# A change to a kernel

A Trainium2 kernel in raw Bass. Each change is traced through the code before it is run; then its result is given, and at the end why.

## The kernel

This version passes the check below. Parts that the changes do not touch are left out, as marked.

~~~python
from contextlib import ExitStack
import concourse.bass as bass
from concourse import mybir
ALU = mybir.AluOpType
ACT = mybir.ActivationFunctionType
F32 = mybir.dt.float32
BF16 = mybir.dt.bfloat16
I32 = mybir.dt.int32
AX_X = mybir.AxisListType.X
ds = bass.ds
P = 128
UNROLL = 4
COPIES = UNROLL
def build_gnn(nc, x, src, dst, edge_type, edge_weight, rel, msg_w, msg_b, upd_w, upd_b, gate_w, gate_b, out):
    N, C = x.shape
    H = C // 2
    E = src.shape[0]
    R = rel.shape[0]
    NB = -(-N // P)
    NBX = NB + 1
    LAST = N - (NB - 1) * P
    ER = max(d for d in range(1, P + 1) if E % d == 0)
    EC = E // ER
    T = -(-((E + NB * (P - 1)) // P) // (2 * UNROLL)) * 2 * UNROLL
    G = T // UNROLL
    PAIRS = G // 2
    RT = max(d for d in range(1, P + 1) if R % d == 0)
    RK = R // RT
    W0 = H + 2
    W1 = C + 2
    ROWS = -(-(N + P) // P) * P
    EPS = 1e-5
    B4 = 4
    CB = C // B4
    NCUM = NBX + 3
    ACT_FROM = NB - NB // 3 + 1
    FB = 5
    assert EC % FB == 0 and C == 2 * P
    rec_dram = nc.dram_tensor("edge_records", [E + P, 4], F32).ap()
    sum_dram = nc.dram_tensor("source_sums", [COPIES * ROWS, W0], F32).ap()
    h_dram = nc.dram_tensor("scaled_nodes", [NB * P, W1], F32).ap()
    r_dram = nc.dram_tensor("gated_relations", [R, W1], F32).ap()
    x_halves = x.rearrange("n (h c) -> (n h) c", h=2)
    with ExitStack() as ctx:
        def sb(name, shape, dt):
            return ctx.enter_context(nc.sbuf_tensor(name, shape, dt))
        def sem(name):
            return ctx.enter_context(nc.semaphore(name))
        bank = [ctx.enter_context(nc.psum_tensor(f"bank{k}", [P, 512], F32)) for k in range(8)]
        nodes = sb("nodes", [P, NBX * C], F32)
        acc0 = sb("acc0", [P, NBX * W0], F32)
        acc1 = sb("acc1", [P, NBX * W1], F32)
        records = sb("records", [P, T * 4], F32)
        tile_base = sb("tile_base", [P, T], F32)
        node_col = sb("node_col", [1, T], I32)
        acc0_col = sb("acc0_col", [1, T], I32)
        acc1_col = sb("acc1_col", [1, T], I32)
        tile_offset = sb("tile_offset", [1, T], I32)
        iota_free = sb("iota_free", [P, P], F32)
        iota_part = sb("iota_part", [P, 1], F32)
        spare = sb("spare", [P, COPIES], F32)
        ident = sb("ident", [P, P], F32)
        earlier = sb("earlier", [P, P], F32)
        later = sb("later", [P, P], F32)
        ones = sb("ones", [P, P], F32)
        ones_bf = sb("ones_bf", [P, 1], BF16)
        dst_scale = sb("dst_scale", [P, NB], F32)
        upd_t = sb("upd_t", [P, 2 * C], F32)
        both_t = sb("both_t", [P, 2 * C], F32)
        msg_bias = sb("msg_bias", [P, C], F32)
# ... lines 71 to 106 left out
        hg = [ring[:, q * UNROLL * W1:(q + 1) * UNROLL * W1] for q in range(2)]
        rg = [ring[:, (2 + q) * UNROLL * W1:(3 + q) * UNROLL * W1] for q in range(2)]
# ... lines 109 to 113 left out
        onehot = [sb(f"onehot{q}", [P, UNROLL * P], BF16) for q in range(2)]
        onehot_w = [sb(f"onehot_w{q}", [P, UNROLL * P], F32) for q in range(2)]
        local = [sb(f"local{q}", [P, UNROLL], F32) for q in range(2)]
        not_neg = sb("not_neg", [P, UNROLL], F32)
        valid = sb("valid", [P, UNROLL], F32)
        src_rel = [sb(f"src_rel{q}", [P, UNROLL], F32) for q in range(2)]
        src_key = [sb(f"src_key{q}", [P, UNROLL], F32) for q in range(2)]
        n_earlier = sb("n_earlier", [P, UNROLL], F32)
        first_rel = sb("first_rel", [P, UNROLL], F32)
        gather_idx = [sb(f"gather_idx{q}", [P, UNROLL], I32) for q in range(2)]
        type_idx = [sb(f"type_idx{q}", [P, UNROLL], I32) for q in range(2)]
        scatter_idx = [sb(f"scatter_idx{q}", [P, UNROLL], I32) for q in range(2)]
        product = [sb(f"product{q}", [P, UNROLL * W1], F32) for q in range(2)]
        assert RK <= UNROLL
        rel_sb, rel_out = product[0][:, 0:RK * C], product[1][:, 0:RK * W1]
        sums4 = [ring[:, q * COPIES * W0:(q + 1) * COPIES * W0] for q in range(2)]
        sums = sb("sums", [P, W0], F32)
        y_node = [sb(f"y_node{q}", [P, C], F32) for q in range(2)]
        deg_dst = sb("deg_dst", [P, NB], F32)
        rdeg_dst = sb("rdeg_dst", [P, NB], F32)
        root_dst = sb("root_dst", [P, NB], F32)
        under_root = [sb(f"under_root{q}", [P, 2], F32) for q in range(2)]
# ... lines 136 to 154 left out
        const_iota = sem("const_iota")
# ... lines 156 to 179 left out
        rec_in = sem("rec_in")
# ... lines 181 to 198 left out
        summed = sem("summed")
        acc0_added = sem("acc0_added")
# ... lines 201 to 213 left out
        x1_ready = sem("x1_ready")
        deg_dst_ready = sem("deg_dst_ready")
        root_dst_ready = sem("root_dst_ready")
        dst_scale_ready = sem("dst_scale_ready")
        h_built = sem("h_built")
        h_stored = [sem(f"h_stored{q}") for q in range(2)]
        acc1_zero = sem("acc1_zero")
        idx1_ready = sem("idx1_ready")
        rows_gathered = [sem(f"rows_gathered{q}") for q in range(2)]
        local1_ready = sem("local1_ready")
        onehot1_ready = sem("onehot1_ready")
        product_ready = sem("product_ready")
        summed1 = sem("summed1")
        acc1_added = sem("acc1_added")
        staged_ready = sem("staged_ready")
        turned_done = sem("turned_done")
        turned_copied = sem("turned_copied")
        linear_done = sem("linear_done")
        x_bias_ready = sem("x_bias_ready")
# ... lines 233 to 241 left out
        out_built = sem("out_built")
        out_stored = [sem(f"out_stored{q}") for q in range(2)]
        def tiles(ap, n):
            return ap.rearrange("p (s c) -> p s c", s=n)
        def columns(engine, table, i, q, most):
            _, values = nc.values_load_multi_w_load_instructions(
                table[0:1, ds(i * (2 * UNROLL) + q * UNROLL, UNROLL)], engines=(engine,), min_val=0, max_val=most,
                skip_runtime_bounds_check_because="the table holds block numbers from 0 to NB times a row's width")
            return values
        block = ctx.enter_context(nc.Block())
        @block.sync
        def _(sp):
            def as_rows(a):
                return a.rearrange("(p c) -> p c", p=ER)
            sp.dma_start(dst_i, as_rows(dst)).then_inc(dst_in, 16)
            sp.dma_start(next_dst[0:ER - 1, :], as_rows(dst)[1:ER, 0:1], allow_slow_non_contiguous=True).then_inc(dst_in, 16)
            sp.dma_start(src_i, as_rows(src)).then_inc(edges_in, 16)
            sp.dma_start(wgt_f, as_rows(edge_weight)).then_inc(edges_in, 16)
            sp.dma_start(typ_i, as_rows(edge_type)).then_inc(edges_in, 16)
            sp.dma_start(tiles(nodes[:, 0:(NB - 1) * C], NB - 1),
                         x[0:(NB - 1) * P, :].rearrange("(b p) c -> p b c", p=P)).then_inc(x_in, 16)
            sp.wait_ge(tail_zero, 1)
            sp.dma_start(nodes[0:LAST, (NB - 1) * C:NB * C], x[(NB - 1) * P:N, :]).then_inc(x_tail_in, 16)
            sp.wait_ge(acc0_zero, 1)
            for k in range(COPIES):
                sp.dma_start(sum_dram[k * ROWS:(k + 1) * ROWS, :].rearrange("(p r) c -> p (r c)", p=P),
                             acc0[:, 0:ROWS // P * W0]).then_inc(zeroed, 16)
            sp.wait_ge(tables_ready, 3)
            sp.wait_ge(rec_ready, 1)
            with sp.Fori(0, PAIRS) as i:
                for s in range(2 * UNROLL):
                    off = sp.value_load(tile_offset[0:1, ds(i * (2 * UNROLL) + s, 1)], min_val=0, max_val=E)
                    sp.dma_start(records[:, ds(i * (8 * UNROLL) + 4 * s, 4)],
                                 rec_dram[ds(off, P), :]).then_inc(rec_in, 16)
                sp.wait_ge(rec_in, i * (32 * UNROLL) + 32 * UNROLL)
                sp.sem_inc(wait_holder, 1)
            sp.wait_ge(rel_ready, 1)
            sp.dma_start(r_dram.rearrange("(k p) c -> p k c", p=RT), tiles(rel_out[0:RT, :], RK)).then_inc(rel_stored, 16)
            for s in range(UNROLL):
                sp.wait_ge(added[s], G * 16)
            sp.wait_ge(summed, G + 2)
            def load_sums(b, q):
                sp.dma_start(tiles(sums4[q], COPIES), sum_dram.rearrange("(k r) c -> r k c", k=COPIES)[ds(b * P, P)]
                             ).then_inc(sums_in[q], 16)
            def store_h(b, q, n):
                sp.wait_ge(h_built, n + 2)
                sp.dma_start(h_dram[ds(b * P, P), :], h_rows[q]).then_inc(h_stored[q], 16)
            load_sums(0, 0)
            load_sums(1, 1)
            with sp.Fori(0, (NB - 1) // 2 - 1) as i:
                for q in range(2):
                    sp.wait_ge(block_summed, i * 2 + (q + 1))
                    load_sums(i * 2 + (q + 2), q)
                    store_h(i * 2 + q, q, i * 2 + (q + 1))
            sp.wait_ge(block_summed, NB - 2)
            load_sums(NB - 1, 0)
            store_h(NB - 3, 0, NB - 2)
            store_h(NB - 2, 1, NB - 1)
            store_h(NB - 1, 0, NB)
            def store_out(b, q, n, rows=P):
                sp.wait_ge(out_built, n)
                sp.dma_start(out[ds(b * P, rows), :], y_out[q][0:rows, :]).then_inc(out_stored[q], 16)
            with sp.Fori(0, (NB - 1) // 2) as i:
                for q in range(2):
                    store_out(i * 2 + q, q, i * 2 + (q + 1))
            store_out(NB - 1, 0, NB, LAST)
            sp.wait_ge(out_stored[0], 16 * ((NB + 1) // 2))
            sp.wait_ge(out_stored[1], 16 * (NB // 2))
        @block.gpsimd
        def _(pool):
            pool.iota(iota_free[:, :], pattern=[[1, P]], base=0, channel_multiplier=0,
                      allow_small_or_imprecise_dtypes=True).then_inc(const_iota, 1)
            pool.iota(iota_part[:, :], pattern=[[1, 1]], base=0, channel_multiplier=1,
                      allow_small_or_imprecise_dtypes=True).then_inc(const_iota, 1)
            pool.iota(spare[:, :], pattern=[[ROWS, COPIES]], base=N, channel_multiplier=1,
                      allow_small_or_imprecise_dtypes=True).then_inc(const_iota, 1)
            pool.iota(limits[:, :], pattern=[[P, NBX + 1]], base=0, channel_multiplier=0,
                      allow_small_or_imprecise_dtypes=True).then_inc(const_iota, 1)
            pool.iota(iota_t, pattern=[[1, T]], base=0, channel_multiplier=0,
                      allow_small_or_imprecise_dtypes=True).then_inc(const_iota, 1)
            pool.iota(odd[:, :], pattern=[[2, NB]], base=-1, channel_multiplier=0,
                      allow_small_or_imprecise_dtypes=True).then_inc(const_iota, 1)
            pool.memset(nodes[:, (NB - 1) * C:NBX * C], 0.0).then_inc(tail_zero, 1)
            pool.memset(pad_rec[:, 0:1], float(2 * NBX * P)).then_inc(const_iota, 1)
            pool.memset(pad_rec[:, 1:4], 0.0).then_inc(const_iota, 1)
            pool.wait_ge(const_iota, 8)
            pool.dma_start(rec_dram[E:E + P, :], pad_rec[:, :]).then_inc(pad_stored, 16)
            rec_fields = rec4.rearrange("p (c f) -> p f c", f=4)
            pool.wait_ge(dst_in, 32)
            pool.tensor_copy(rec_fields[:, 0, :], dst_i).then_inc(rec_built, 1)
            pool.wait_ge(edges_in, 48)
            pool.tensor_copy(rec_fields[:, 1, :], src_i).then_inc(rec_built, 1)
            pool.tensor_copy(rec_fields[:, 2, :], wgt_f).then_inc(rec_built, 1)
            pool.tensor_copy(rec_fields[:, 3, :], typ_i).then_inc(rec_built, 1)
            pool.memset(acc0[:, :], 0.0).then_inc(acc0_zero, 1)
# ... lines 337 to 342 left out
            with pool.Else():
                pool.wait_ge(pos_ready, 1)
                with pool.Fori(0, EC // FB) as j:
                    pool.tensor_copy(fb_idx[0:ER, :], pos_i[:, ds(j * FB, FB)]).then_inc(fb_copied, 1)
                    pool.tensor_copy(fb_rec[0:ER, :], rec4[:, ds(j * (4 * FB), 4 * FB)]).then_inc(fb_copied, 1)
                    pool.wait_ge(fb_copied, j * 2 + 2)
                    pool.sem_inc(wait_holder, 1)
                    for s in range(FB):
                        pool.indirect_dma_start(rec_dram[0:E, :], bass.IndirectOffsetOnAxis(ap=fb_idx[0:ER, s:s + 1], axis=0),
                                                fb_rec[0:ER, 4 * s:4 * s + 4], None).then_inc(rec_stored, 16)
                    pool.wait_ge(rec_stored, j * (16 * FB) + 16 * FB)
                    pool.sem_inc(wait_holder, 1)
            pool.wait_ge(pad_stored, 16)
            pool.sem_inc(rec_ready, 1)
            def may_gather(n):
                pool.wait_ge(idx_ready, n)
                pool.wait_ge(summed, n)
                pool.sem_inc(wait_holder, 1)
            def gather(s, q):
                pool.indirect_dma_start(xg[q][:, s * H:(s + 1) * H], None, x_halves,
                                        bass.IndirectOffsetOnAxis(ap=gather_idx[q][:, s:s + 1], axis=0)
                                        ).then_inc(x_gathered[q], 16)
            def may_add(n):
                pool.wait_ge(scatter_idx_ready, n)
                pool.wait_ge(degree_ready, n)
                pool.wait_ge(combined_copied, n)
                pool.sem_inc(wait_holder, 1)
            def add_rows(s, q, n, first=False):
                if not first:
                    pool.wait_ge(added[s], (n - 1) * 16)
                    pool.sem_inc(wait_holder, 1)
                pool.indirect_dma_start(sum_dram, bass.IndirectOffsetOnAxis(ap=scatter_idx[q][:, s:s + 1], axis=0),
                                        combined[q][:, s * W0:(s + 1) * W0], None,
                                        compute_op=ALU.add).then_inc(added[s], 16)
            def gathers_and_adds(n, q, first=False):
                may_gather(n + 1)
                gather(0, 1 - q)
                may_add(n)
                for s in range(UNROLL):
                    if s:
                        gather(s, 1 - q)
                    add_rows(s, q, n, first)
# ... lines 385 to 387 left out
            pool.wait_ge(zeroed, 16 * COPIES)
            gathers_and_adds(1, 0, first=True)
            with pool.Fori(1, PAIRS) as i:
                gathers_and_adds(i * 2, 1)
                gathers_and_adds(i * 2 + 1, 0)
            may_add(G)
            for s in range(UNROLL):
                add_rows(s, 1, G)
            pool.wait_ge(rel_stored, 16)
            pool.wait_ge(h_stored[0], 16 * ((NB + 1) // 2))
            pool.wait_ge(h_stored[1], 16 * (NB // 2))
            with pool.Fori(0, PAIRS) as i:
                for q in range(2):
                    n = i * 2 + (q + 1)
                    pool.wait_ge(idx1_ready, n)
                    pool.wait_ge(product_ready, n)
                    pool.sem_inc(wait_holder, 1)
                    for s in range(UNROLL):
                        pool.indirect_dma_start(hg[q][:, s * W1:(s + 1) * W1], None, h_dram,
                                                bass.IndirectOffsetOnAxis(ap=gather_idx[q][:, s:s + 1], axis=0)
                                                ).then_inc(rows_gathered[q], 16)
                        pool.indirect_dma_start(rg[q][:, s * W1:(s + 1) * W1], None, r_dram,
                                                bass.IndirectOffsetOnAxis(ap=type_idx[q][:, s:s + 1], axis=0)
                                                ).then_inc(rows_gathered[q], 16)
            def add_bias(b, q, n):
                pool.wait_ge(bias_added, n)
                pool.sem_inc(wait_holder, 1)
                pool.tensor_tensor(x_bias[q], nodes[:, ds(b * C, C)], upd_bias[:, :], ALU.add).then_inc(x_bias_ready, 1)
            pool.wait_ge(product_ready, G + 2)
            with pool.Fori(0, (NB - 1) // 2) as i:
                for q in range(2):
                    add_bias(i * 2 + q, q, i * 2 + (q + 1))
            add_bias(NB - 1, 0, NB)
        @block.scalar
        def _(act):
            def blocks(w):
                return [[w[0], w[1], w[2], w[3]], [w[1], w[0], w[3], w[2]],
                        [w[2], w[3], w[0], w[1]], [w[3], w[2], w[1], w[0]]]
            for m, w in enumerate((msg_w, upd_w)):
                for o, line in enumerate(blocks(w)):
                    for c, piece in enumerate(line):
                        p0, c0 = (o % 2) * CB, (2 * m + o // 2) * C + c * CB
                        act.dma_start(w_nat[p0:p0 + CB, c0:c0 + CB], piece).then_inc(weights_in, 16)
            act.dma_start(tiles(rel_sb[0:RT, :], RK), rel.rearrange("(k p) c -> p k c", p=RT)).then_inc(weights_in, 16)
            act.dma_start(gate_wb[:, :], gate_w.broadcast_to([P, C])).then_inc(weights_in, 16)
            act.dma_start(gate_bb[:, :], gate_b.rearrange("(a b) -> a b", b=1).broadcast_to([P, 1])).then_inc(weights_in, 16)
            act.dma_start(bias_raw[:, :], upd_b.rearrange("(a b) c -> a (b c)", a=1).broadcast_to([P, C])
                          ).then_inc(weights_in, 16)
            act.dma_start(bias_col[:, :], msg_b.rearrange("(k b) c -> (b c) k", k=2), allow_slow_non_contiguous=True).then_inc(weights_in, 16)
            act.wait_ge(counted, 1)
            act.wait_ge(const_iota, 8)
            for n, b in enumerate(range(ACT_FROM, NB)):
                act.activation(junk_bf, block_bf, ACT.Sign, bias=odd[0:ER, b:b + 1], scale=-2.0,
                               accum_out=cum_act[0:ER, b:b + 1]).then_inc(counted_act, 1)
                act.wait_ge(counted_act, n + 1)
            def rec_col(i, q, f):
                return records[:, ds(i * (8 * UNROLL) + 4 * UNROLL * q, 4 * UNROLL)].rearrange(
                    "p (s f) -> p s f", f=4)[:, :, f]
            def indices(i, q, peel):
                act.wait_ge(rec_in, i * (32 * UNROLL) + 32 * UNROLL)
                if not peel:
                    act.wait_ge(x_gathered[q], i * (16 * UNROLL))
                act.activation(gather_idx[q][:, :], rec_col(i, q, 1), ACT.Copy, scale=2.0, bias=1.0).then_inc(idx_ready, 1)
            def copies(i, q, peel):
                n = i * 2 + (q + 1)
                act.wait_ge(spread_done, n)
                act.copy(spread_sb, bank[2][:, :]).then_inc(spread_copied, 1)
                act.wait_ge(combined_done, n)
                if not peel:
                    for s in range(UNROLL):
                        act.wait_ge(added[s], (n - 2) * 16)
                act.copy(tiles(combined[q], UNROLL)[:, :, 0:H], tiles(bank[3][:, :], UNROLL)).then_inc(combined_copied, 1)
            indices(0, 0, True)
            indices(0, 1, True)
            copies(0, 0, True)
            indices(1, 0, False)
            copies(0, 1, True)
            act.wait_ge(gate_lin, RK + 1)
            act.activation(gate[0:RT, :], gate_z[0:RT, :], ACT.Sigmoid, bias=gate_bb[0:RT, :]).then_inc(gate_ready, 1)
            with act.Fori(1, PAIRS - 1) as i:
                indices(i, 1, False)
# ... lines 469 to 483 left out
            for k in range(2):
                act.wait_ge(folded, 3 + k)
                act.copy(both_t[:, k * C:(k + 1) * C], bank[6 + k][:, 0:C]).then_inc(fold_ready, 1)
            act.wait_ge(folded, 5)
            act.copy(msg_bias[:, :], bank[5][:, 0:C]).then_inc(fold_ready, 1)
            act.sem_inc(h_built, 2)
            act.wait_ge(rel_stored, 16)
            act.wait_ge(deg_dst_ready, 1)
            act.activation(root_dst[:, :], deg_dst[:, :], ACT.Sqrt).then_inc(root_dst_ready, 1)
            def node_roots(q, n):
                act.wait_ge(eps_added, n)
                act.activation(roots[q][:, :], under_root[q][:, :], ACT.Sqrt).then_inc(roots_ready, 1)
            def scaled_rows(b, q, n, i):
                act.wait_ge(x1_ready, n)
                if i is not None:
                    act.wait_ge(h_stored[q], i * 16)
                act.mul(h_rows[q][:, 0:C], nodes[:, ds(b * C, C)], rroots[q][:, 0:1])
                act.copy(h_rows[q][:, C:C + 2], rroots[q][:, :]).then_inc(h_built, 1)
            node_roots(0, 1)
            node_roots(1, 2)
            scaled_rows(0, 0, 1, None)
            node_roots(0, 3)
            scaled_rows(1, 1, 2, None)
            with act.Fori(1, (NB - 1) // 2) as i:
                for q in range(2):
                    node_roots(1 - q, i * 2 + (q + 2))
                    scaled_rows(i * 2 + q, q, i * 2 + (q + 1), i)
            scaled_rows(NB - 1, 0, NB, (NB - 1) // 2)
            def indices1(i, q, peel):
                if not peel:
                    act.wait_ge(rows_gathered[q], i * (32 * UNROLL))
                act.copy(gather_idx[q][:, :], rec_col(i, q, 1))
                act.copy(type_idx[q][:, :], rec_col(i, q, 3)).then_inc(idx1_ready, 1)
            for q in range(2):
                indices1(0, q, True)
            with act.Fori(1, PAIRS) as i:
                for q in range(2):
                    indices1(i, q, False)
            def stage(b, q):
                act.copy(staged[q][:, 0:C], nodes[:, ds(b * C, C)])
                act.copy(staged[q][:, C:2 * C], acc1[:, ds(b * W1, C)]).then_inc(staged_ready, 1)
            def copy_turned(q, n):
                act.wait_ge(turned_done, n)
                act.copy(turned[q][:, :], bank[q][:, :]).then_inc(turned_copied, 1)
            def root(q, n):
                act.wait_ge(eps1_added, n)
                act.activation(roots[q][:, 1:2], under_root[q][:, 1:2], ACT.Sqrt).then_inc(std_ready, 1)
            act.wait_ge(acc1_added, UNROLL * (G + 1))
            stage(0, 0)
            stage(1, 1)
# ... lines 534 to 546 left out
        def _(dve):
            count = [0]
            def link(ins):
                count[0] += 1
                ins.then_inc(prep, 1)
                dve.wait_ge(prep, count[0])
# ... lines 553 to 556 left out
            link(dve.tensor_scalar(work_a.bitcast(I32), dst_i, P.bit_length() - 1, None, ALU.arith_shift_right))
            dve.tensor_copy(block_bf, work_a.bitcast(I32)).then_inc(counted, 1)
            link(dve.tensor_scalar(next_dst[0:ER - 1, :], next_dst[0:ER - 1, :], P.bit_length() - 1, None,
                                   ALU.arith_shift_right))
# ... lines 561 to 566 left out
            dve.tensor_tensor(cum[0:ER, NBX + 1:NBX + 2], cum[0:ER, NBX + 1:NBX + 2],
                              cum[0:ER, NBX + 2:NBX + 3], ALU.add).then_inc(disorder_counted, 1)
            link(dve.memset(cum[0:ER, NB:NB + 2], float(EC)))
            for b in range(1, ACT_FROM):
                dve.tensor_scalar(work_a.bitcast(BF16)[:, 0:EC], block_bf, float(b), 0.0, ALU.is_lt, ALU.add,
                                  accum_out=cum[0:ER, b:b + 1]).then_inc(counted, 1)
                dve.wait_ge(counted, b + 1)
                if b == 2:
                    dve.wait_ge(prep_pe, 1)
                    dve.tensor_copy(disorder[:, :], bank[4][0:1, 2:3]).then_inc(disorder_set, 1)
                    dve.wait_ge(const_iota, 8)
                    dve.tensor_scalar(ident[:, :], iota_free[:, :], iota_part[:, :], None, ALU.is_equal).then_inc(const_done, 1)
                    dve.tensor_scalar(earlier[:, :], iota_free[:, :], iota_part[:, :], None, ALU.is_lt).then_inc(const_done, 1)
                    dve.tensor_scalar(later[:, :], iota_free[:, :], iota_part[:, :], None, ALU.is_gt).then_inc(const_done, 1)
            dve.wait_ge(counted_act, NB - ACT_FROM)
            link(dve.tensor_scalar(cum[0:ER, ACT_FROM:NB], cum_act[0:ER, ACT_FROM:NB], float(EC), 0.5, ALU.add, ALU.mult))
            dve.tensor_tensor(bucket[0:ER, :], cum[0:ER, 1:NBX + 1], cum[0:ER, 0:NBX], ALU.subtract).then_inc(counted, 1)
            dve.wait_ge(prep_pe, 2)
            link(dve.tensor_copy(starts[0:NBX, 0:2], bank[4][0:NBX, 0:2]))
            link(dve.tensor_tensor(starts[0:NBX, 2:3], starts[0:NBX, 1:2], starts[0:NBX, 0:1], ALU.subtract))
# ... lines 587 to 599 left out
            dve.scalar_tensor_tensor(out=in_block, in0=iota_t[0:NBX, :], scalar=starts[0:NBX, 4:5], in1=below_next,
                                     op0=ALU.is_ge, op1=ALU.mult).then_inc(table_sel, 1)
            dve.wait_ge(prep_pe, 4)
            TH = T // 2
# ... lines 604 to 640 left out
            def field(i, q, f):
                return records[:, ds(i * (8 * UNROLL) + 4 * UNROLL * q, 4 * UNROLL)].rearrange(
                    "p (s f) -> p s f", f=4)[:, :, f]
            def bcast(ap):
                return ap.unsqueeze(2).broadcast_to([P, UNROLL, P])
            def every(ap):
                return ap.unsqueeze(1).broadcast_to([P, UNROLL, P])
# ... lines 648 to 669 left out
            def equal_sources(q, n):
                dve.wait_ge(keys_spread, n)
                dve.tensor_tensor(tiles(same, UNROLL), tiles(bank[q][:, :], UNROLL), bcast(src_key[q][:, :]),
                                  ALU.is_equal).then_inc(same_ready, 1)
# ... lines 674 to 690 left out
            def add_sums(i, q, n):
                cols = columns(mybir.EngineType.DVE, acc0_col, i, q, NB * W0)
                dve.wait_ge(summed, n + 2)
                for s in range(UNROLL):
                    here = acc0[:, ds(cols[s], H + 1)]
                    dve.wait_ge(acc0_added, n * UNROLL + s)
                    dve.tensor_tensor(here, here, bank[4 + s // 2][:, (s % 2) * C:(s % 2) * C + H + 1],
                                      ALU.add).then_inc(acc0_added, 1)
# ... lines 699 to 743 left out
            def mean_and_var(q, n, y_sem, stats_sem, var_sem, eps_sem):
                dve.bn_stats(stats[:, :], y_node[q][:, :]).then_inc(stats_sem, 1)
                dve.wait_ge(stats_sem, n)
                dve.sem_inc(wait_holder, 1)
                dve.bn_aggr(mean_var[q][:, :], stats[:, :]).then_inc(var_sem, 1)
                dve.wait_ge(var_sem, n)
                dve.tensor_scalar(under_root[q][:, 1:2], mean_var[q][:, 1:2], EPS, None, ALU.add).then_inc(eps_sem, 1)
            def residual0(b, q, n, i):
# ... lines 752 to 756 left out
                dve.scalar_tensor_tensor(out=y_node[q][:, H:C], in0=acc0[:, ds(b * W0, H)], scalar=rdeg_dst[:, ds(b, 1)],
                                         in1=nodes[:, ds(b * C + H, H)], op0=ALU.mult, op1=ALU.add).then_inc(y_ready, 1)
                dve.wait_ge(deg_src_ready, n)
                dve.reciprocal(rdeg_src[:, :], under_root[q][:, 0:1]).then_inc(rdeg_ready, 1)
                dve.wait_ge(rdeg_ready, n)
                dve.scalar_tensor_tensor(out=y_node[q][:, 0:H], in0=sums[:, 0:H], scalar=rdeg_src[:, 0:1],
                                         in1=nodes[:, ds(b * C, H)], op0=ALU.mult, op1=ALU.add).then_inc(y_ready, 1)
                dve.wait_ge(y_ready, n * 2)
                mean_and_var(q, n, y_ready, stats_ready, var_ready, eps_added)
            def normalise0(b, q, n):
                dve.wait_ge(roots_ready, n)
                dve.wait_ge(h_built, n)
                dve.reciprocal(rroots[q][:, :], roots[q][:, :]).then_inc(rroots_ready, 1)
                dve.wait_ge(rroots_ready, n)
                dve.tensor_scalar(nodes[:, ds(b * C, C)], y_node[q][:, :], mean_var[q][:, 0:1], rroots[q][:, 1:2],
                                  ALU.subtract, ALU.mult).then_inc(x1_ready, 1)
            residual0(0, 0, 1, 0)
            with dve.Fori(0, (NB - 1) // 2) as i:
# ... lines 775 to 777 left out
                normalise0(i * 2 + 1, 1, i * 2 + 2)
            normalise0(NB - 1, 0, NB)
            dve.wait_ge(acc1_zero, 1)
            def onehots(i, q):
                n = i * 2 + (q + 1)
                dve.tensor_tensor(local[q][:, :], field(i, q, 0),
                                  tile_base[:, ds(i * (2 * UNROLL) + q * UNROLL, UNROLL)],
                                  ALU.subtract).then_inc(local1_ready, 1)
                dve.wait_ge(local1_ready, n)
                dve.wait_ge(summed1, n)
                dve.tensor_tensor(tiles(onehot_w[q][:, :], UNROLL), every(iota_free[:, :]), bcast(local[q][:, :]),
                                  ALU.is_equal).then_inc(onehot1_ready, 1)
            def products(i, q):
                dve.wait_ge(rows_gathered[q], i * (32 * UNROLL) + 32 * UNROLL)
                dve.tensor_tensor(product[q][:, :], hg[q], rg[q], ALU.mult).then_inc(product_ready, 1)
            def add_sums1(i, q):
                n = i * 2 + (q + 1)
                cols = columns(mybir.EngineType.DVE, acc1_col, i, q, NB * W1)
                dve.wait_ge(summed1, n + 2)
                for s in range(UNROLL):
                    here = acc1[:, ds(cols[s], C + 1)]
                    dve.wait_ge(acc1_added, n * UNROLL + s)
                    dve.tensor_tensor(here, here, bank[4 * q + s][:, 0:C + 1], ALU.add).then_inc(acc1_added, 1)
            dve.sem_inc(product_ready, 2)
            dve.sem_inc(acc1_added, UNROLL)
            onehots(0, 0)
            onehots(0, 1)
            products(0, 0)
            products(0, 1)
            add_sums1(0, 0)
            onehots(1, 0)
            with dve.Fori(1, PAIRS - 1) as i:
                products(i, 0)
                add_sums1(i - 1, 1)
                onehots(i, 1)
                products(i, 1)
                add_sums1(i, 0)
                onehots(i + 1, 0)
            products(PAIRS - 1, 0)
            add_sums1(PAIRS - 2, 1)
            onehots(PAIRS - 1, 1)
            products(PAIRS - 1, 1)
            add_sums1(PAIRS - 1, 0)
            add_sums1(PAIRS - 1, 1)
            def residual1(b, q, n):
                dve.wait_ge(linear_done, n)
                dve.scalar_tensor_tensor(out=agg_part, in0=msg_bias[:, :], scalar=acc1[:, ds(b * W1 + C, 1)],
                                         in1=bank[4 + q][:, 0:C], op0=ALU.mult, op1=ALU.add).then_inc(agg_ready, 1)
                dve.wait_ge(agg_ready, n)
                dve.scalar_tensor_tensor(out=y_node[q][:, :], in0=agg_part, scalar=dst_scale[:, ds(b, 1)],
                                         in1=bank[2 + q][:, 0:C], op0=ALU.mult, op1=ALU.add).then_inc(linear_taken, 1)
                dve.wait_ge(linear_taken, n + 2)
                dve.wait_ge(x_bias_ready, n)
                dve.tensor_tensor(y_node[q][:, :], y_node[q][:, :], x_bias[q], ALU.add).then_inc(bias_added, 1)
                dve.wait_ge(bias_added, n + 2)
                mean_and_var(q, n, bias_added, stats1_ready, var1_ready, eps1_added)
            def normalise1(q, n, i):
                dve.wait_ge(std_ready, n)
                dve.reciprocal(rroots[q][:, 1:2], roots[q][:, 1:2]).then_inc(rstd_ready, 1)
                dve.wait_ge(rstd_ready, n)
                if i is not None:
                    dve.wait_ge(out_stored[q], i * 16)
                dve.tensor_scalar(y_out[q], y_node[q][:, :], mean_var[q][:, 0:1], rroots[q][:, 1:2],
                                  ALU.subtract, ALU.mult).then_inc(out_built, 1)
            dve.sem_inc(bias_added, 2)
            dve.sem_inc(linear_taken, 2)
# ... lines 844 to 856 left out
        def _(pe):
# ... lines 858 to 870 left out
            TH = T // 2
# ... lines 872 to 884 left out
            def spread_keys(q, n):
                pe.wait_ge(key_ready, n)
                for s in range(UNROLL):
                    mm = pe.matmul(bank[q][:, s * P:(s + 1) * P], src_key[q][:, s:s + 1].broadcast_to([P, P]),
                                   ident[:, :], start=True, stop=True)
                mm.then_inc(keys_spread, 1)
            def edges0(i, last=False):
                for q in range(2):
# ... lines 893 to 903 left out
                    for s in range(UNROLL):
                        mm = pe.matmul(bank[3][:, s * P:(s + 1) * P], spread_sb[:, s * P:(s + 1) * P],
                                       nodes[:, ds(cols[s], H)], start=True, stop=True)
                    mm.then_inc(combined_done, 1)
                    pe.wait_ge(x_gathered[q], i * (16 * UNROLL) + 16 * UNROLL)
                    pe.wait_ge(acc0_added, n * UNROLL)
                    for s in range(UNROLL):
                        c0 = (s % 2) * C
                        pe.matmul(bank[4 + s // 2][:, c0:c0 + H], onehot_w[q][:, s * P:(s + 1) * P],
                                  xg[q][:, s * H:(s + 1) * H], start=True, stop=True)
                        mm = pe.matmul(bank[4 + s // 2][:, c0 + H:c0 + H + 1], onehot[q][:, s * P:(s + 1) * P],
                                       ones_bf[:, :], start=True, stop=True)
                    mm.then_inc(summed, 1)
            spread_keys(0, 1)
            with pe.Fori(0, PAIRS - 1) as i:
                edges0(i)
            edges0(PAIRS - 1, last=True)
            pe.wait_ge(acc0_added, UNROLL * (G + 1))
            pe.wait_ge(negated, 6)
            for k in range(2):
                for o in range(2):
                    mm = pe.transpose(bank[6 + k][:, o * P:(o + 1) * P],
                                      w_nat[:, (2 + o) * C + k * P:(2 + o) * C + (k + 1) * P], ident[:, :])
                mm.then_inc(folded, 1)
            pe.wait_ge(fold_ready, 2)
            for k in range(2):
                for o in range(2):
                    mm = pe.matmul(bank[6 + k][:, 0:C], w_nat[:, o * C + k * P:o * C + (k + 1) * P],
                                   upd_t[:, o * C:(o + 1) * C], start=(o == 0), stop=(o == 1))
                mm.then_inc(folded, 1)
            for o in range(2):
                mm = pe.matmul(bank[5][:, 0:C], bias_col[:, o:o + 1].broadcast_to([P, P]),
                               upd_t[:, o * C:(o + 1) * C], start=(o == 0), stop=(o == 1))
            mm.then_inc(folded, 1)
            pe.wait_ge(fold_ready, 5)
            pe.sem_inc(summed1, 2)
            with pe.Fori(0, PAIRS) as i:
                for q in range(2):
                    n = i * 2 + (q + 1)
                    pe.wait_ge(onehot1_ready, n)
                    pe.wait_ge(product_ready, n + 2)
                    pe.wait_ge(acc1_added, n * UNROLL)
                    for s in range(UNROLL):
                        mm = pe.matmul(bank[4 * q + s][:, 0:C + 1], onehot_w[q][:, s * P:(s + 1) * P],
                                       product[q][:, s * W1:s * W1 + C + 1], start=True, stop=True)
                    mm.then_inc(summed1, 1)
            def turn(q, n):
                pe.wait_ge(staged_ready, n)
                for k in range(4):
                    mm = pe.transpose(bank[q][:, k * P:(k + 1) * P], staged[q][:, k * P:(k + 1) * P], ident[:, :])
                mm.then_inc(turned_done, 1)
            def node_products(q, n):
                pe.wait_ge(turned_copied, n)
                pe.wait_ge(linear_taken, n)
                for m, w in enumerate((upd_t, both_t)):
                    for k in range(2):
                        mm = pe.matmul(bank[2 + 2 * m + q][:, 0:C], turned[q][:, (2 * m + k) * P:(2 * m + k + 1) * P],
                                       w[:, k * C:(k + 1) * C], start=(k == 0), stop=(k == 1))
                mm.then_inc(linear_done, 1)
            pe.wait_ge(acc1_added, UNROLL * (G + 1))
            turn(0, 1)
            with pe.Fori(0, (NB - 1) // 2) as i:
# ... lines 966 to 969 left out
_INS = ['x', 'src', 'dst', 'edge_type_500', 'edge_weight', 'L1_gnn_relation_emb', 'L1_gnn_msg_w', 'L1_gnn_msg_b',
        'L1_gnn_upd_w', 'L1_gnn_upd_b', 'L1_gnn_gate_w', 'L1_gnn_gate_b']
def kernel(**inputs):
# ... lines 973 to 978 left out
    for name in _INS:
        a = _np.ascontiguousarray(inputs[name])
        arrays[f"in_{name}_dram"] = a
        args.append(nc.dram_tensor(f"in_{name}_dram", a.shape, _mybir.dt.from_np(a.dtype), kind="ExternalInput").ap())
    shape = tuple(inputs['x'].shape)
    args.append(nc.dram_tensor("out_0_dram", shape, _mybir.dt.float32, kind="ExternalOutput").ap())
# ... lines 985 to 988 left out
~~~

## The check

Each version is built for the chip and then run in the instruction-level simulator with its race detector on. The run must end, and the outputs must be finite and agree with the reference within bounds. A version can fail by a data race, a semaphore race, a deadlock, NaN or inf, wrong values, a read of memory that it has not written, or a refusal by the build. The simulator fills memory that was never written with NaN and refuses most reads of bytes that still belong to an earlier tile.

## Change 1, to the kernel above

~~~diff
--- before.py
+++ after.py
@@ -10,6 +10,7 @@
 ds = bass.ds
 P = 128
 UNROLL = 4
+BY_DMA = UNROLL - 1
 COPIES = UNROLL
 def build_gnn(nc, x, src, dst, edge_type, edge_weight, rel, msg_w, msg_b, upd_w, upd_b, gate_w, gate_b, out):
     N, C = x.shape
@@ -52,12 +53,17 @@
         acc1 = sb("acc1", [P, NBX * W1], F32)
         records = sb("records", [P, T * 4], F32)
         tile_base = sb("tile_base", [P, T], F32)
-        node_col = sb("node_col", [1, T], I32)
-        acc0_col = sb("acc0_col", [1, T], I32)
+        tables0 = sb("tables0", [P, 3 * T], I32)
+        tile_offset = tables0[0:1, 0:T]
+        node_col = tables0[0:1, T:2 * T]
+        acc0_col = tables0[0:1, 2 * T:3 * T]
         acc1_col = sb("acc1_col", [1, T], I32)
-        tile_offset = sb("tile_offset", [1, T], I32)
+        rel_rest = tables0.bitcast(F32)[0:RT, 0:RK * W1]
+        rel_part = [tables0.bitcast(BF16)[0:RT, (2 + k) * RK * W1:(3 + k) * RK * W1] for k in range(3)]
+        assert 5 * RK * W1 <= 2 * 3 * T
         iota_free = sb("iota_free", [P, P], F32)
         iota_part = sb("iota_part", [P, 1], F32)
+        iota_type = sb("iota_type", [P, RK], F32)
         spare = sb("spare", [P, COPIES], F32)
         ident = sb("ident", [P, P], F32)
         earlier = sb("earlier", [P, P], F32)
@@ -122,7 +128,11 @@
         first_rel = sb("first_rel", [P, UNROLL], F32)
         gather_idx = [sb(f"gather_idx{q}", [P, UNROLL], I32) for q in range(2)]
         type_idx = [sb(f"type_idx{q}", [P, UNROLL], I32) for q in range(2)]
+        type_col = [sb(f"type_col{q}", [P, 1], F32) for q in range(2)]
         scatter_idx = [sb(f"scatter_idx{q}", [P, UNROLL], I32) for q in range(2)]
+        type_onehot = onehot
+        type_bank = [bank[4], bank[5]]
+        row_bank = [bank[6], bank[7]]
         product = [sb(f"product{q}", [P, UNROLL * W1], F32) for q in range(2)]
         assert RK <= UNROLL
         rel_sb, rel_out = product[0][:, 0:RK * C], product[1][:, 0:RK * W1]
@@ -220,6 +230,12 @@
         acc1_zero = sem("acc1_zero")
         idx1_ready = sem("idx1_ready")
         rows_gathered = [sem(f"rows_gathered{q}") for q in range(2)]
+        rel_loaded = sem("rel_loaded")
+        rel_split = sem("rel_split")
+        type_col_ready = sem("type_col_ready")
+        types_spread = sem("types_spread")
+        type_onehot_ready = sem("type_onehot_ready")
+        rel_rows_ready = sem("rel_rows_ready")
         local1_ready = sem("local1_ready")
         onehot1_ready = sem("onehot1_ready")
         product_ready = sem("product_ready")
@@ -248,6 +264,7 @@
                 table[0:1, ds(i * (2 * UNROLL) + q * UNROLL, UNROLL)], engines=(engine,), min_val=0, max_val=most,
                 skip_runtime_bounds_check_because="the table holds block numbers from 0 to NB times a row's width")
             return values
+        GATHERED = 16 * (UNROLL + BY_DMA)
         block = ctx.enter_context(nc.Block())
         @block.sync
         def _(sp):
@@ -319,12 +336,14 @@
                       allow_small_or_imprecise_dtypes=True).then_inc(const_iota, 1)
             pool.iota(iota_t, pattern=[[1, T]], base=0, channel_multiplier=0,
                       allow_small_or_imprecise_dtypes=True).then_inc(const_iota, 1)
+            pool.iota(iota_type[:, :], pattern=[[RT, RK]], base=0, channel_multiplier=1,
+                      allow_small_or_imprecise_dtypes=True).then_inc(const_iota, 1)
             pool.iota(odd[:, :], pattern=[[2, NB]], base=-1, channel_multiplier=0,
                       allow_small_or_imprecise_dtypes=True).then_inc(const_iota, 1)
             pool.memset(nodes[:, (NB - 1) * C:NBX * C], 0.0).then_inc(tail_zero, 1)
             pool.memset(pad_rec[:, 0:1], float(2 * NBX * P)).then_inc(const_iota, 1)
             pool.memset(pad_rec[:, 1:4], 0.0).then_inc(const_iota, 1)
-            pool.wait_ge(const_iota, 8)
+            pool.wait_ge(const_iota, 9)
             pool.dma_start(rec_dram[E:E + P, :], pad_rec[:, :]).then_inc(pad_stored, 16)
             rec_fields = rec4.rearrange("p (c f) -> p f c", f=4)
             pool.wait_ge(dst_in, 32)
@@ -394,6 +413,17 @@
             for s in range(UNROLL):
                 add_rows(s, 1, G)
             pool.wait_ge(rel_stored, 16)
+            pool.wait_ge(rec_in, 16 * T)
+            pool.wait_ge(summed, G + 2)
+            pool.wait_ge(acc0_added, UNROLL * (G + 1))
+            pool.dma_start(tiles(rel_rest, RK), r_dram.rearrange("(k p) c -> p k c", p=RT)).then_inc(rel_loaded, 16)
+            pool.wait_ge(rel_loaded, 16)
+            for k in range(3):
+                pool.tensor_copy(rel_part[k], rel_rest).then_inc(rel_split, 1)
+                pool.wait_ge(rel_split, 2 * k + 1)
+                if k < 2:
+                    pool.tensor_tensor(rel_rest, rel_rest, rel_part[k], ALU.subtract).then_inc(rel_split, 1)
+                    pool.wait_ge(rel_split, 2 * k + 2)
             pool.wait_ge(h_stored[0], 16 * ((NB + 1) // 2))
             pool.wait_ge(h_stored[1], 16 * (NB // 2))
             with pool.Fori(0, PAIRS) as i:
@@ -406,9 +436,10 @@
                         pool.indirect_dma_start(hg[q][:, s * W1:(s + 1) * W1], None, h_dram,
                                                 bass.IndirectOffsetOnAxis(ap=gather_idx[q][:, s:s + 1], axis=0)
                                                 ).then_inc(rows_gathered[q], 16)
-                        pool.indirect_dma_start(rg[q][:, s * W1:(s + 1) * W1], None, r_dram,
-                                                bass.IndirectOffsetOnAxis(ap=type_idx[q][:, s:s + 1], axis=0)
-                                                ).then_inc(rows_gathered[q], 16)
+                        if s < BY_DMA:
+                            pool.indirect_dma_start(rg[q][:, s * W1:(s + 1) * W1], None, r_dram,
+                                                    bass.IndirectOffsetOnAxis(ap=type_idx[q][:, s:s + 1], axis=0)
+                                                    ).then_inc(rows_gathered[q], 16)
             def add_bias(b, q, n):
                 pool.wait_ge(bias_added, n)
                 pool.sem_inc(wait_holder, 1)
@@ -435,7 +466,7 @@
                           ).then_inc(weights_in, 16)
             act.dma_start(bias_col[:, :], msg_b.rearrange("(k b) c -> (b c) k", k=2), allow_slow_non_contiguous=True).then_inc(weights_in, 16)
             act.wait_ge(counted, 1)
-            act.wait_ge(const_iota, 8)
+            act.wait_ge(const_iota, 9)
             for n, b in enumerate(range(ACT_FROM, NB)):
                 act.activation(junk_bf, block_bf, ACT.Sign, bias=odd[0:ER, b:b + 1], scale=-2.0,
                                accum_out=cum_act[0:ER, b:b + 1]).then_inc(counted_act, 1)
@@ -511,7 +542,10 @@
             scaled_rows(NB - 1, 0, NB, (NB - 1) // 2)
             def indices1(i, q, peel):
                 if not peel:
-                    act.wait_ge(rows_gathered[q], i * (32 * UNROLL))
+                    act.wait_ge(types_spread, i * 2 + (q - 1))
+                act.copy(type_col[q][:, :], rec_col(i, q, 3)[:, BY_DMA:UNROLL]).then_inc(type_col_ready, 1)
+                if not peel:
+                    act.wait_ge(rows_gathered[q], i * GATHERED)
                 act.copy(gather_idx[q][:, :], rec_col(i, q, 1))
                 act.copy(type_idx[q][:, :], rec_col(i, q, 3)).then_inc(idx1_ready, 1)
             for q in range(2):
@@ -574,7 +608,7 @@
                 if b == 2:
                     dve.wait_ge(prep_pe, 1)
                     dve.tensor_copy(disorder[:, :], bank[4][0:1, 2:3]).then_inc(disorder_set, 1)
-                    dve.wait_ge(const_iota, 8)
+                    dve.wait_ge(const_iota, 9)
                     dve.tensor_scalar(ident[:, :], iota_free[:, :], iota_part[:, :], None, ALU.is_equal).then_inc(const_done, 1)
                     dve.tensor_scalar(earlier[:, :], iota_free[:, :], iota_part[:, :], None, ALU.is_lt).then_inc(const_done, 1)
                     dve.tensor_scalar(later[:, :], iota_free[:, :], iota_part[:, :], None, ALU.is_gt).then_inc(const_done, 1)
@@ -784,41 +818,48 @@
                                   tile_base[:, ds(i * (2 * UNROLL) + q * UNROLL, UNROLL)],
                                   ALU.subtract).then_inc(local1_ready, 1)
                 dve.wait_ge(local1_ready, n)
-                dve.wait_ge(summed1, n)
+                dve.wait_ge(summed1, n * UNROLL)
                 dve.tensor_tensor(tiles(onehot_w[q][:, :], UNROLL), every(iota_free[:, :]), bcast(local[q][:, :]),
                                   ALU.is_equal).then_inc(onehot1_ready, 1)
+            def type_onehots(q, n):
+                dve.wait_ge(types_spread, n)
+                dve.tensor_tensor(tiles(type_onehot[q][0:RT, :], RK),
+                                  type_bank[q][0:RT, 0:P].unsqueeze(1).broadcast_to([RT, RK, P]),
+                                  iota_type[0:RT, :].unsqueeze(2).broadcast_to([RT, RK, P]),
+                                  ALU.is_equal).then_inc(type_onehot_ready, 1)
             def products(i, q):
-                dve.wait_ge(rows_gathered[q], i * (32 * UNROLL) + 32 * UNROLL)
-                dve.tensor_tensor(product[q][:, :], hg[q], rg[q], ALU.mult).then_inc(product_ready, 1)
+                dve.wait_ge(rows_gathered[q], i * GATHERED + GATHERED)
+                dve.wait_ge(summed1, (i * 2 + (q + 1)) * UNROLL)
+                dve.tensor_tensor(product[q][:, 0:BY_DMA * W1], hg[q][:, 0:BY_DMA * W1], rg[q][:, 0:BY_DMA * W1], ALU.mult)
+                dve.wait_ge(rel_rows_ready, i * 2 + (q + 1))
+                dve.tensor_tensor(product[q][:, BY_DMA * W1:BY_DMA * W1 + C + 1], hg[q][:, BY_DMA * W1:BY_DMA * W1 + C + 1],
+                                  row_bank[q][:, 0:C + 1], ALU.mult).then_inc(product_ready, 1)
             def add_sums1(i, q):
                 n = i * 2 + (q + 1)
                 cols = columns(mybir.EngineType.DVE, acc1_col, i, q, NB * W1)
-                dve.wait_ge(summed1, n + 2)
                 for s in range(UNROLL):
                     here = acc1[:, ds(cols[s], C + 1)]
+                    dve.wait_ge(summed1, n * UNROLL + UNROLL + s + 1)
                     dve.wait_ge(acc1_added, n * UNROLL + s)
-                    dve.tensor_tensor(here, here, bank[4 * q + s][:, 0:C + 1], ALU.add).then_inc(acc1_added, 1)
+                    dve.tensor_tensor(here, here, bank[s][:, 0:C + 1], ALU.add).then_inc(acc1_added, 1)
             dve.sem_inc(product_ready, 2)
             dve.sem_inc(acc1_added, UNROLL)
+            type_onehots(0, 1)
+            type_onehots(1, 2)
             onehots(0, 0)
-            onehots(0, 1)
-            products(0, 0)
-            products(0, 1)
-            add_sums1(0, 0)
-            onehots(1, 0)
-            with dve.Fori(1, PAIRS - 1) as i:
-                products(i, 0)
-                add_sums1(i - 1, 1)
-                onehots(i, 1)
-                products(i, 1)
-                add_sums1(i, 0)
-                onehots(i + 1, 0)
-            products(PAIRS - 1, 0)
-            add_sums1(PAIRS - 2, 1)
-            onehots(PAIRS - 1, 1)
-            products(PAIRS - 1, 1)
-            add_sums1(PAIRS - 1, 0)
-            add_sums1(PAIRS - 1, 1)
+            def edges1(i, last=False):
+                for q in range(2):
+                    products(i, q)
+                    if not last:
+                        type_onehots(q, i * 2 + (q + 3))
+                    if q == 0:
+                        onehots(i, 1)
+                    elif not last:
+                        onehots(i + 1, 0)
+                    add_sums1(i, q)
+            with dve.Fori(0, PAIRS - 1) as i:
+                edges1(i)
+            edges1(PAIRS - 1, last=True)
             def residual1(b, q, n):
                 dve.wait_ge(linear_done, n)
                 dve.scalar_tensor_tensor(out=agg_part, in0=msg_bias[:, :], scalar=acc1[:, ds(b * W1 + C, 1)],
@@ -936,17 +977,40 @@
                                upd_t[:, o * C:(o + 1) * C], start=(o == 0), stop=(o == 1))
             mm.then_inc(folded, 1)
             pe.wait_ge(fold_ready, 5)
-            pe.sem_inc(summed1, 2)
-            with pe.Fori(0, PAIRS) as i:
+            pe.sem_inc(summed1, 2 * UNROLL)
+            def spread_types(q, n):
+                pe.wait_ge(type_col_ready, n)
+                pe.matmul(type_bank[q][:, 0:P], type_col[q][:, :].broadcast_to([P, P]), ident[:, :], start=True,
+                          stop=True).then_inc(types_spread, 1)
+            def relation_rows(q, n):
+                pe.wait_ge(type_onehot_ready, n)
+                for part in range(3):
+                    for k in range(RK):
+                        mm = pe.matmul(row_bank[q][:, 0:C + 1], type_onehot[q][0:RT, k * P:(k + 1) * P],
+                                       rel_part[part][:, k * W1:k * W1 + C + 1], start=(part == 0 and k == 0),
+                                       stop=(part == 2 and k == RK - 1))
+                mm.then_inc(rel_rows_ready, 1)
+            def edges1(i, last=False):
                 for q in range(2):
                     n = i * 2 + (q + 1)
+                    if not last:
+                        spread_types(q, n + 2)
                     pe.wait_ge(onehot1_ready, n)
                     pe.wait_ge(product_ready, n + 2)
-                    pe.wait_ge(acc1_added, n * UNROLL)
                     for s in range(UNROLL):
-                        mm = pe.matmul(bank[4 * q + s][:, 0:C + 1], onehot_w[q][:, s * P:(s + 1) * P],
-                                       product[q][:, s * W1:s * W1 + C + 1], start=True, stop=True)
-                    mm.then_inc(summed1, 1)
+                        pe.wait_ge(acc1_added, (n - 1) * UNROLL + (s + 1))
+                        pe.matmul(bank[s][:, 0:C + 1], onehot_w[q][:, s * P:(s + 1) * P],
+                                  product[q][:, s * W1:s * W1 + C + 1], start=True, stop=True).then_inc(summed1, 1)
+                    if not last:
+                        relation_rows(q, n + 2)
+            spread_types(0, 1)
+            spread_types(1, 2)
+            pe.wait_ge(rel_split, 5)
+            relation_rows(0, 1)
+            relation_rows(1, 2)
+            with pe.Fori(0, PAIRS - 1) as i:
+                edges1(i)
+            edges1(PAIRS - 1, last=True)
             def turn(q, n):
                 pe.wait_ge(staged_ready, n)
                 for k in range(4):
~~~

### Trace

1. The diff, in order.
- `BY_DMA = 3`.
- `tables0` [P, 3T] replaces three [1, T] tables; `rel_rest` and three `rel_part` overlay it. `iota_type` is added.
- `type_col`, `type_onehot = onehot`, `type_bank` = banks 4, 5 and `row_bank` = banks 6, 7 are added, with six semaphores and `GATHERED` = 112.
- Pool: one more iota (`const_iota` waits 8 → 9), a load and split of the relations, and 7 gathers per group.
- ACT: `type_col` copy. DVE: `type_onehots`, a split product, a new loop order, per-slot waits.
- PE: `spread_types`, `relation_rows`, sums in banks 0..3 with one increment per matmul.

2. Constants. The name `edge_type_500` suggests R = 500, so RT = 125, RK = 4 and W1 = 258. The assert needs 5160 <= 6T, or T >= 860; E is not printed. The three old tables took 12T bytes per partition and `tables0` takes 12T. `rel_rest` covers bf16 positions 0..2063; the parts start at 2064, 3096 and 4128. They are disjoint and aligned. Growth is a few dozen bytes.

3. `const_iota`: seven iotas plus two `pad_rec` memsets give 9. Printed waits on Pool, ACT and DVE all say 9.

4. Is the overlay written while a table is still read? Before the load Pool waits `rec_in` 16*T (every SP load issued after its `value_load`, and landed), `summed` G+2 (PE's last edges0 group, after its `node_col` loads) and `acc0_added` UNROLL*(G+1) (DVE's last addition, after its `acc0_col` loads). `rec_in` receives 8*16 per pair over PAIRS pairs, which is 16T. `acc1_col` stays separate. edges0 is partly left out, but its closing matmuls follow `cols`. No printed reader remains.

5. Split. `rel_stored` 16 precedes the load from `r_dram`, and `rel_loaded` 16 precedes the copy. `rel_split`: copy 1, subtract 2, copy 3, subtract 4, copy 5; the waits are 1, 2, 3, 4, 5. Each Pool read-after-write is waited for, and PE waits 5. Pool touches only SBUF. Three bf16 pieces carry about 24 bits, enough for fp32 values, and they accumulate in fp32 PSUM.

6. Does the matmul select the right row? `iota_type[p,k]` = p + 125k. The load puts row k*125+p at partition p, block k. `spread_types` gives out[m,n] = type[n]. The one-hot is [125, 4, 128], and `tiles(...)` of 512 columns by RK = 4 gives 128 per piece, matching. Twelve matmuls with lhsT [125,128] and rhs [125,257] form one group: start at part 0, k 0; stop at part 2, k 3. The output [128,257] fits a bank, and both operands are bf16. DVE has at most one PSUM input in each new instruction.

7. `type_col`. ACT waits `types_spread` n-2 before writing group n (i=1, q=0: at least 1; i=1, q=1: at least 2). The same q's earlier matmul has read it. `rec_col(...)[:, 3:4]` is [P,1].

8. `type_bank` reuse. PE writes bank 4+q for n+2 at step n. PE passed `type_onehot_ready` n in `relation_rows(q, n)`, issued at step n-2 or in the prologue, so DVE's read is over. First use: PE has passed `fold_ready` 5 and the final `acc0_added`; `type_col_ready` 1 comes after `scaled_rows(NB - 1...)`, which waits `x1_ready` NB, so even hidden residual0 readers on DVE are behind it.

9. `type_onehot` reuse. DVE writes group n after `types_spread` n. PE issued `relation_rows(q, n-2)` before that spread (n=3: prologue before step 1). The Trainium skill's TensorE page says matmuls complete in program order, so the count covers the older readers. For n=1 edges0 is complete. Could `h_rows` live in `onehot`? It needs 1032 bytes and `onehot` has 1024, so it cannot.

10. `row_bank` reuse. At step n PE passes `product_ready` n+2, meaning product n is done (two were seeded), then rewrites `row_bank[q]` for n+2. DVE may then read only `row_bank[1-q]`, another bank.

11. `summed1`. Seed 8; group m, slot s brings 8+4(m-1)+s+1. `add_sums1` waits 4n+4+s+1, the same number. `onehots` waits 4n: n=1: 4, n=2: 8, n=3: 12, meaning group 1 is finished. `products` waits 4n before overwriting `product[q]`; the moved order made that wait necessary, and it is present. Last, n=G: 4G means group G-2 is complete.

12. `acc1_added`. Seed 4. PE waits 4(n-1)+s+1; group n-1 slot s reaches 4+4(n-2)+s+1, equal. n=1, s=3 needs 4, met by the seed. So bank[s] is rewritten only after its read, while DVE reads other banks. The total is 4(G+1), as later waits want.

13. The first product instruction carries no increment. It is followed on the same engine by the one that increments `product_ready`. The skill describes VectorE as strict FIFO with the next operation held until the pipe drains; they write disjoint columns and neither reads the other. PE's read of slots 0..2 is covered. Columns read by matmul in slot 3 are 3*W1..3*W1+256, all written; column 257 is unread. `rg` slot 3 is neither gathered nor read.

14. `rows_gathered`: 7 DMAs of 16 are 112 per group. ACT waits i*112 and DVE (i+1)*112, the full count each time. Pool's `product_ready` n protects `hg` and `rg` from group n-2.

15. Is there a cycle? Prologue: DVE seeds `product_ready`, waits `types_spread` 1 and 2; PE issues both spreads before waiting `rel_split` 5; ACT supplies the columns after the node phase; Pool's split needs only finished phases. Step n on PE: spread n+2 needs `type_col_ready` n+2, hence gathers n-1, hence product n-3: available. DVE at n: product n needs `rel_rows_ready` n, issued by PE at step n-2 after DVE's `type_onehots` n, done at its step n-2. Then `type_onehots` n+2 needs a spread PE issues before waiting for product n. `onehots` n+1 needs group n-1 summed, which needs additions n-2. Last pair: no spread, one-hot or row for G+1; spreads reach G in the step n=G-2. No wait is left without an increment.

16. Tail. The turn writes bank 0 after the final `acc1_added`; banks 4 and 5 were last read as `type_bank` long before. Pool's `x_bias` waits `product_ready` G+2, after all ring reads.

17. Weighing. No printed step fails. Remaining doubt lies in hidden lines, in T against the assert, and in how the handle accepts `bitcast`. The riskiest new access is the relation load over the live column tables, closed by `pool.wait_ge(acc0_added, UNROLL * (G + 1))` with its two companions. The forecast is a pass.

Verdict before the run: it passes the check (chance of passing: 82 in 100).

### Result

The version passed the check.

## Why change 1 passed

A near version failed with a data race:

~~~text
PsumBankConflict: PSUM bank conflict (core 0): DVE READ(bank6) and the earlier PE WRITE(bank6) both use PSUM bank 6, partitions 0-31, and nothing orders them: the earlier instruction is PE instruction #4447 and engine DVE is only synchronized with PE instructions through #4434.
Prior Instruction I-2775 :  PE Matmult wait:S[type_col_ready]>=R[PE_tmp_2772] out=[dt.float32@bank6_set+384:[[512, 128], [1, 128]]] in=[dt.float32@ident_set:[[128, 128], [1, 128]], dt.float32@type_col0_set:[[1, 128], [0, 128]]] start_tensor_calc=True stop_tensor_calc=True tile_size=(128, 128) tile_position=(0, 0)  update:S[types_spread]++1
[cut]
~~~

From that version to this one (the hunks that bear on the fault; one other is left out):

~~~diff
--- before.py
+++ after.py
@@ -132,5 +132,6 @@
         scatter_idx = [sb(f"scatter_idx{q}", [P, UNROLL], I32) for q in range(2)]
         type_onehot = onehot
-        type_bank = [bank[6], bank[7]]
+        type_bank = [bank[4], bank[5]]
+        row_bank = [bank[6], bank[7]]
         product = [sb(f"product{q}", [P, UNROLL * W1], F32) for q in range(2)]
         assert RK <= UNROLL
@@ -833,5 +834,5 @@
                 dve.wait_ge(rel_rows_ready, i * 2 + (q + 1))
                 dve.tensor_tensor(product[q][:, BY_DMA * W1:BY_DMA * W1 + C + 1], hg[q][:, BY_DMA * W1:BY_DMA * W1 + C + 1],
-                                  type_bank[q][:, 0:C + 1], ALU.mult).then_inc(product_ready, 1)
+                                  row_bank[q][:, 0:C + 1], ALU.mult).then_inc(product_ready, 1)
             def add_sums1(i, q):
                 n = i * 2 + (q + 1)
@@ -980,5 +981,5 @@
             def spread_types(q, n):
                 pe.wait_ge(type_col_ready, n)
-                pe.matmul(type_bank[q][:, 3 * P:4 * P], type_col[q][:, :].broadcast_to([P, P]), ident[:, :], start=True,
+                pe.matmul(type_bank[q][:, 0:P], type_col[q][:, :].broadcast_to([P, P]), ident[:, :], start=True,
                           stop=True).then_inc(types_spread, 1)
             def relation_rows(q, n):
@@ -986,5 +987,5 @@
                 for part in range(3):
                     for k in range(RK):
-                        mm = pe.matmul(type_bank[q][:, 0:C + 1], type_onehot[q][0:RT, k * P:(k + 1) * P],
+                        mm = pe.matmul(row_bank[q][:, 0:C + 1], type_onehot[q][0:RT, k * P:(k + 1) * P],
                                        rel_part[part][:, k * W1:k * W1 + C + 1], start=(part == 0 and k == 0),
                                        stop=(part == 2 and k == RK - 1))
~~~

The easiest place to break was the early spread. At step n, PE runs `spread_types(q, n + 2)` before `pe.wait_ge(product_ready, n + 2)`. With two seeded counts, that later wait is the one that means the relation rows for product n have been read. So the spread may run while DVE still reads the relation rows for product n. This is safe because `type_bank = [bank[4], bank[5]]` and `row_bank = [bank[6], bank[7]]` are apart. To reuse its own bank the spread needs only `type_onehot_ready` n, which `relation_rows(q, n)` waited for earlier. The rewrite of `row_bank[q]` comes after the product wait.

In the near version both used `type_bank = [bank[6], bank[7]]`. The message names PE I-2775, the matmul that waits on `type_col_ready` and writes bank6 at +384. The DVE read is not printed. It is likely the product's `type_bank[q][:, 0:C + 1]`, since the one-hot read waits for its own spread. Columns 0..256 and 384..511 are disjoint, yet the bank and partitions 0-31 are shared. DVE was synchronized with PE only through #4434, and the spread was #4447.

The rule is that two engines on one bank and quadrant need an order. It comes from the message and the Trainium skill's PSUM page, where such an overlap on trn2 raises `PSUM_COLLISION`.

The trace in hindsight. The forecast was right. Steps 8 and 10 decide it together: the spread waits on the one-hot read, the row write on the product. Neither says that the early spread is safe only because the banks differ, and step 17 ranks the table overlay first.

Step 11 is false in "the moved order made that wait necessary". `onehots` for group n already waited 4n on DVE before `products`, and `add_sums1` for n-1 had reached 4(n-1)+8 = 4n+4.

Step 13 overstates "the next operation held until the pipe drains". The VectorE page adds that an operation that is not held starts earlier.

Step 4 leaned on the partly hidden edges0, and steps 2 and 6 took R = 500 from a name. The pass settles the assert, `bitcast` and hidden lines for the checker only.

To carry over. When a matmul is issued ahead of the wait that frees a PSUM bank's reader, check that its output lies in another bank than that reader's, since disjoint columns of one bank and quadrant still conflict.
